# A change to a kernel

A Trainium2 kernel in raw Bass. Each change is traced through the code before it is run; then its result is given, and at the end why.

## The inputs

From the reference program:

~~~python
kernel_name = 'mk_adaln_ffn_d2_seqx_r4_14c0d7'
~~~

The reference program's inputs, by name, type and shape:

~~~text
x: float32 [8, 256, 256]
cond_8: float32 [8, 8]
L0_cond_W_base: float32 [256, 256]
L0_cond_b_base: float32 [256]
L0_cond_As: float32 [8, 16, 256]
L0_cond_Bs: float32 [8, 256, 16]
L0_ffn_ln_g: float32 [256]
L0_ffn_ln_b: float32 [256]
L0_ffn_aw1: float32 [256, 1024]
L0_ffn_ab1: float32 [1024]
L0_ffn_aw2: float32 [1024, 256]
L0_ffn_ab2: float32 [256]
L0_ffn_gate_w: float32 [256, 6]
L0_ffn_gate_b: float32 [6]
L0_ffn_ew1: float32 [6, 256, 512]
L0_ffn_eb1: float32 [6, 512]
L0_ffn_ew2: float32 [6, 512, 256]
L0_ffn_eb2: float32 [6, 256]
L0_ffn_gens: float32 [4, 256, 256]
L0_ffn_gc_w: float32 [512, 1]
L0_ffn_gc_b: float32 [1]
L1_cond_weight: float32 [8, 256, 256]
L1_cond_mask: float32 [256, 256]
L1_cond_bias: float32 [256]
L1_ffn_router_w: float32 [256, 14]
L1_ffn_rms_w: float32 [14, 256]
L1_ffn_w1: float32 [14, 256, 512]
L1_ffn_w2: float32 [14, 512, 256]
L1_ffn_rms_w_s: float32 [2, 256]
L1_ffn_w1_s: float32 [2, 256, 512]
L1_ffn_w2_s: float32 [2, 512, 256]
~~~

## The kernel

This version passes the check below. Parts that the changes do not touch are left out, as marked.

~~~python
import math
from contextlib import ExitStack
import concourse.bass as bass
import numpy as np
from concourse import mybir
F32 = mybir.dt.float32
I32 = mybir.dt.int32
U32 = mybir.dt.uint32
ALU = mybir.AluOpType
ACT = mybir.ActivationFunctionType
AX = mybir.AxisListType
P = 128
B, TOK, D = 8, 256, 256
T = B * TOK
NT = T // P
PER_BATCH = TOK // P
KC = D // P
HID = 512
HC = HID // P
UNIT = KC * HID + HC * D
W2_AT = KC * HID
SLOTS = 16
TOPK = 2
BLK = 512
NBLK = T // BLK
# ... lines 26 to 34 left out
DENSE_BEFORE = (1, 2)
EXPERTS = (6, 14)
DENSE_SLOT = (8, 0)
EXPERT_SLOT = (10, 2)
def routed_tiles(n_experts):
    return (TOPK * T + n_experts * (P - 1)) // P
TILES = tuple(routed_tiles(e) for e in EXPERTS)
# ... lines 42 to 62 left out
for _name, _n in (("ab1", 2 * HC), ("gate_w", KC * EXPERTS[0]),
                  ("router_w", KC * EXPERTS[1]), ("rms", SLOTS * KC)):
# ... lines 65 to 90 left out
class Chain:
    def __init__(self, eng, sem, per):
        self.eng, self.sem, self.per = eng, sem, per
        self.base, self.k = 0, 0
    def start(self, item):
        self.base, self.k = item * self.per, 0
# ... lines 97 to 100 left out
    def wait(self):
        self.eng.wait_ge(self.sem, self.base + self.k)
    def then(self, instruction):
        self.did(instruction)
        self.wait()
def after(eng, sem, step, lag, back, per=1):
# ... lines 107 to 109 left out
def two_layers(nc, x_rows, x_cols, cond, lora, rows, cols, units0, units1, eb1, eb2, gens, gens_t,
               w1c, mask1c, consts, identity2, out):
    ctx = ExitStack()
    with ctx:
# ... lines 114 to 120 left out
        units = sb("units", [P, SLOTS, UNIT])
# ... lines 122 to 126 left out
        scan_on = sb("scan_on", [P, max(EXPERTS), NT])
        row = sb("row", [P, NROWS])
        col = sb("col", [P, NCOLS])
        crep = sb("crep", [P, B])
        c2 = sb("c2", [P, B])
        ring = sb("ring", [P, 4096])
        half = sb("half", [P, 1])
        abel_dot = sb("abel_dot", [P, NT])
        logits = sb("logits", [P, NT, 16])
        top = sb("top", [P, NT, 8])
        top_i = sb("top_i", [P, NT, 8], U32)
        gate_w8 = sb("gate_w8", [P, TOPK, NT])
        pos_i = sb("pos_i", [P, TOPK, NT], I32)
        table = sb("table", [P, 2, max(TILES)], I32)
        small = sb("small", [P, 32])
        small_i = sb("small_i", [P, 12], I32)
        row_sum = sb("row_sum", [P, 2])
        neg_mean = sb("neg_mean", [P, 2])
        sq_sum = sb("sq_sum", [P, 2])
        var = sb("var", [P, 2])
        rstd = sb("rstd", [P, 2])
        inv = sb("inv", [P, NT])
        rot_dot = sb("rot_dot", [P, 2])
        gate = sb("gate", [P, 2])
        def cn(name):
            at, n = CONSTS[name]
            return con[:, at:at + n]
        ident, upper, ones, lane_mask, iota_e, iota_t = (
            cn(n) for n in ("ident", "upper", "ones", "lanes", "iota_e", "iota_t"))
        def r(name):
            at, n = ROWS[name]
            return row[:, at:at + n]
        def cl(name):
            at, n = COLS[name]
            return col[:, at:at + n]
        ab1 = cl("ab1")
# ... lines 163 to 169 stand in the diff
        v, at = cut(at, 2 * D)
        c_row = v.rearrange("p (s d) -> p s d", s=2)
        v, at = cut(at, 2 * D)
        g_row = v.rearrange("p (s d) -> p s d", s=2)
        v, at = cut(at, 2 * D)
        x_t = v.rearrange("p (s k t) -> p s k t", s=2, k=KC)
        v, at = cut(at, 2 * D)
        m_col = v.rearrange("p (s k t) -> p s k t", s=2, k=KC)
        v, at = cut(at, 2 * D)
        less = v.rearrange("p (s d) -> p s d", s=2)
        v, at = cut(at, 2 * D)
        act_junk, dve_junk = v[:, 0:D], v[:, D:2 * D]
        assert at + D <= 4096
        zeros = ring[:, 4096 - D:4096]
        hid_col = ring[:, :].rearrange("p (c t) -> p c t", c=2 * HC)
        at = 0
        q_row = z_all[:, NT - 2:NT, :]
        v, at = cut(at, 2 * D)
        q_col = v.rearrange("p (s k t) -> p s k t", s=2, k=KC)
        v, at = cut(at, 2 * HID)
        q_hidc = v.rearrange("p (s c t) -> p s c t", s=2, c=HC)
        v, at = cut(at, 2 * D)
        q_out = v.rearrange("p (s d) -> p s d", s=2)
        v, at = cut(at, 2 * W2_AT)
        q_w1 = v.rearrange("p (s n) -> p s n", s=2)
        assert at <= 4096
        flat = units[:, :, :].rearrange("p s n -> p (s n)")
        def mats(slot):
            return units[:, slot, :].rearrange("p (g k c) -> p g k c", g=GENS, k=KC)
        A_, AT_, A2_, TR_, PU_, V_ = (mats(s) for s in range(6))
        weff = units[:, 6:8, :].rearrange("p s n -> p (s n)").rearrange("p (b k o) -> p b k o", b=B, k=KC)
        eb1_col = sb("eb1_col", [P, EXPERTS[0] * HC])
        eb2_sb = z_all[:, 0:EXPERTS[0], :].rearrange("p e d -> p (e d)")
        wbot = units[:, 14:16, :].rearrange("p s n -> p (s n)").rearrange("p (b k o) -> p b k o", b=B, k=KC)
        cond_w = [weff, wbot]
        abel = units[:, 6:8, :].rearrange("p s n -> p (s n)").rearrange("p (t d) -> p t d", t=NT)
# ... lines 206 to 221 left out
        for l, (slot, at) in enumerate(((7, EXPERTS[0] * HID - UNIT), (15, 0))):
# ... lines 223 to 238 left out
        s_unit1 = [sem(f"unit1_{i}_loaded") for i in range(SLOTS)]
# ... lines 240 to 268 left out
        s_rms = sem("unit_scaled")
        class Layer:
            pass
        L = []
        for l in range(2):
# ... lines 274 to 293 left out
            y.w1 = sem(f"first_weights_copied{l}")
# ... lines 295 to 334 left out
        EARLY = EXPERTS[0]
        UNITS1_FIRST = (12, 13)
        UNITS1_EARLY = (0, 1, 2, 3, 4, 5)
        UNITS1_LATE = (6, 7, 10, 11, 14, 15)
# ... lines 339 to 345 left out
        def _(sp):
# ... lines 347 to 385 left out
            def routed(l):
                y = L[l]
                all_scattered(sp, y)
                def step(st):
                    if st.has(0):
                        s, t = st.slot(0), st.tile(0)
                        after(sp, y.qt, st, 0, 2)
                        sp.dma_start(q_row[:, s, :], queue[l][bass.ds(t * P, P), :]).then_inc(y.qload[s], 16)
                    if l == 0 and st.i is None and 2 <= st.k < 2 + NWCHUNK:
                        load_masked(st.k - 2)
                    if st.has(STORE_LAG):
                        s, t = st.slot(STORE_LAG), st.tile(STORE_LAG)
                        sp.wait_ge(y.oc, t + 1)
                        sp.dma_start(answer[l][bass.ds(t * P, P), :], q_out[:, s, :]).then_inc(y.ostore[s], 16)
# ... lines 400 to 402 left out
            for s in UNITS1_FIRST:
                sp.dma_start(units[:, s, :], units1[s]).then_inc(s_unit1[s], 16)
# ... lines 405 to 415 left out
            for s in UNITS1_EARLY:
                sp.dma_start(units[:, s, :], units1[s]).then_inc(s_unit1[s], 16)
# ... lines 418 to 421 left out
            for s in (8, 9):
                sp.dma_start(units[:, s, :], units1[s]).then_inc(s_unit1[s], 16)
# ... lines 424 to 426 left out
            for s in UNITS1_LATE:
                if s == SLOTS - 1:
                    sp.wait_ge(L[1].route, ROUTE_STEPS[1])
                sp.dma_start(units[:, s, :], units1[s]).then_inc(s_unit1[s], 16)
            routed(1)
            out_v = out.rearrange("(n p) d -> n p d", p=P)
            def store(st):
                if st.has(0):
# ... lines 435 to 439 left out
                    sp.dma_start(out_v[bass.ds(t, 1), :, :].rearrange("a p d -> (a p) d"),
                                 res[:, bass.ds(t, 1), :].rearrange("p a d -> p (a d)")).then_inc(s_out[s], 16)
# ... lines 442 to 445 left out
        def _(pool):
            nc.gpsimd.memset(half[:, :], -0.5).then_inc(s_zero, 1)
            pool.wait_ge(s_zero, 2)
            def entry(l):
                y, q = L[l], ENTRY_LAG[l]
                powers = Chain(pool, y.pow, POW_STEPS[l])
                def step(st):
# ... lines 453 to 458 left out
                    powers.then(nc.gpsimd.tensor_scalar(var[:, s:s + 1], sq_sum[:, s:s + 1], 1.0 / D,
                                                        (1e-5, 1.1920929e-07)[l], ALU.mult, ALU.add))
                    powers.did(nc.gpsimd.tensor_tensor(rstd[:, s:s + 1], var[:, s:s + 1], half[:, :], ALU.pow))
                    if l == 1:
                        powers.wait()
                        powers.did(nc.gpsimd.tensor_tensor(inv[:, t:t + 1], var[:, s:s + 1], rstd[:, s:s + 1], ALU.mult))
                    if l == 0:
                        pool.wait_ge(s_x[t // GROUP], 16)
                        nc.gpsimd.tensor_tensor(res[:, t, :], c_row[:, s, :], res[:, t, :], ALU.add).then_inc(s_res, 1)
# ... lines 468 to 471 left out
            def scatter(l):
# ... lines 473 to 476 left out
                for t in range(NT):
                    for k in range(TOPK):
                        nc.gpsimd.indirect_dma_start(
                            queue[l], bass.IndirectOffsetOnAxis(pos_i[:, k, t:t + 1].bitcast(U32), 0),
                            z_all[:, t, :], None).then_inc(y.scat[t >= EARLY], 16)
            def mask_weights():
                pool.wait_ge(s_rc, 2)
                nc.gpsimd.tensor_tensor(kron.rearrange("p (b t) -> p b t", t=LANES),
                                        lane_mask.unsqueeze(1).broadcast_to([P, B, LANES]),
                                        crep[:, :].unsqueeze(2).broadcast_to([P, B, LANES]), ALU.mult).then_inc(s_kron, 1)
                pool.wait_ge(s_wc, 32 * NWCHUNK)
                for q in range(NWCHUNK):
                    nc.gpsimd.tensor_tensor(wch[q], wch[q], mch[q], ALU.mult).then_inc(s_wmul, 1)
            def gather(l):
# ... lines 491 to 497 left out
                for t in range(NT):
                    for k in range(TOPK):
                        to = z_all[:, t, :] if k == 0 else second[:, t, :]
                        nc.gpsimd.indirect_dma_start(
                            to, None, answer[l],
                            bass.IndirectOffsetOnAxis(pos_i[:, k, t:t + 1].bitcast(U32), 0)).then_inc(y.gather[t // GROUP], 16)
# ... lines 504 to 512 left out
        def _(act):
# ... lines 514 to 563 left out
            def route_exp(l):
# ... lines 565 to 568 left out
                if l == 1:
                    e = scratch[l][:, 1, 0:NT * EXPERTS[1]]
                    nc.scalar.activation(e, e, ACT.Exp).then_inc(y.expd, 1)
            def ranks(l):
                y = L[l]
                act.wait_ge(y.rank, 2)
                for a, bank in ((4, 1), (5, 0)):
                    n = NT * EXPERTS[l]
                    nc.scalar.copy(scratch[l][:, a, 0:n], ps[bank][:, 0:n]).then_inc(y.ranked, 1)
            def exponentials():
# ... lines 579 to 585 left out
                turns = act.value_load(small_i[0:1, 1:2], min_val=1, max_val=100)
# ... lines 587 to 611 left out
            def dense(l, blocks, after_routed, between=None):
                y = L[l]
                if l == 0 and not after_routed:
                    act.wait_ge(y.norm, NT)
                    act.wait_ge(s_res, NT)
                if after_routed:
                    for s in range(2):
                        act.wait_ge(y.ostore[s], 16 * ((TILES[l] + 1 - s) // 2))
                def one(i):
                    for c in range(2 * HC):
                        if between and c == RANK_AT[l]:
                            between(l)
                        act.wait_ge(y.dh, 2 * HC * i + c + 1)
                        if l == 0 and not after_routed and c == 2 * HC - 1:
                            act.wait_ge(s_qzero[0], 16)
                        if l == 0:
                            nc.scalar.activation(hid_col[:, c, :], ps[HID_BANKS[l][c % 4]][:, :], ACT.Gelu,
                                                 bias=ab1[:, c:c + 1]).then_inc(y.da, 1)
                        else:
                            nc.scalar.activation(hid_col[:, c, :], ps[HID_BANKS[l][c % 4]][:, :], ACT.Silu).then_inc(y.da, 1)
                        if l == 0 and not after_routed and c >= GENS:
                            scale(A_, 7, c - GENS)
                    if between and RANK_AT[l] == 2 * HC:
                        between(l)
                if len(blocks) == 1:
                    one(blocks[0])
                else:
                    with act.Fori(blocks[0], blocks[-1] + 1) as i:
                        one(i)
# ... lines 641 to 643 left out
            dense(0, range(DENSE_BEFORE[0]), False, ranks)
            exponentials()
            routed(0)
            dense(0, range(DENSE_BEFORE[0], NBLK), True)
            entry(1)
            route_exp(1)
            dense(1, [0], False, ranks)
            dense(1, range(1, DENSE_BEFORE[1]), False)
            routed(1)
            dense(1, range(DENSE_BEFORE[1], NBLK), True)
        @block.vector
        def _(dve):
            V = nc.vector
            def prepare():
# ... lines 658 to 663 left out
                V.tensor_scalar(c2[:, :], crep[:, :], 2.0, None, ALU.mult).then_inc(s_prep, 1)
                dve.wait_ge(s_prep, 4)
                for b in range(B):
                    V.tensor_scalar(bsw[:, b, :], bsT, c2[:, b:b + 1], None, ALU.mult).then_inc(s_bsw, 1)
                for b in range(B):
                    dve.wait_ge(s_weffmm, b + 1)
                    V.tensor_tensor(weff[:, b, :, :].rearrange("p k o -> p (k o)"), ps[b % 4][:, :], wbaseT,
                                    ALU.add).then_inc(s_weff, 1)
# ... lines 672 to 674 left out
            def entry(l):
                y, q = L[l], ENTRY_LAG[l]
                stat = Chain(dve, y.stat, ROW_STEPS[l])
                E = EXPERTS[l]
                def step(st):
                    if st.has(q + 2):
# ... lines 681 to 683 left out
                        if l == 0:
                            V.scalar_tensor_tensor(z_all[:, t, :], g_row[:, s, :], rstd[:, s:s + 1], r("ln_b"),
                                                   ALU.mult, ALU.add).then_inc(y.norm, 1)
                        else:
                            V.tensor_scalar(z_all[:, t, :], c_row[:, s, :], rstd[:, s:s + 1], None, ALU.mult
                                            ).then_inc(y.norm, 1)
                    if st.has(q + 4):
                        s, t = st.slot(q + 4), st.tile(q + 4)
                        dve.wait_ge(y.lg, t + 1)
                        if l == 0:
                            V.tensor_tensor(logits[:, t, 0:E], ps[7][:, 0:E], r("gate_b")[:, 0:E], ALU.add).then_inc(y.lgc, 1)
                        else:
                            dve.wait_ge(y.pow, (t + 1) * POW_STEPS[1])
                            V.tensor_scalar(logits[:, t, 0:E], ps[6][:, 0:E], inv[:, t:t + 1], None, ALU.mult).then_inc(y.lgc, 1)
# ... lines 698 to 701 left out
                    if l == 1 and st.has(2):
# ... lines 703 to 705 left out
                        V.scalar_tensor_tensor(res[:, t, :], less[:, s, :], gate[:, s:s + 1], res[:, t, :],
                                               ALU.mult, ALU.add).then_inc(s_x1, 1)
                    if st.has(q):
# ... lines 709 to 713 left out
                        if l == 0:
                            after(dve, s_res, st, q, 2)
                            stat.then(V.scalar_tensor_tensor(c_row[:, s, :], ps[t % 4][:, 0:D], 1.0, r("b_base"),
                                                             ALU.mult, ALU.add, accum_out=row_sum[:, s:s + 1]))
                            stat.then(V.tensor_scalar(neg_mean[:, s:s + 1], row_sum[:, s:s + 1], -1.0 / D, None, ALU.mult))
                            stat.did(V.scalar_tensor_tensor(g_row[:, s, :], c_row[:, s, :], neg_mean[:, s:s + 1], r("ln_g"),
                                                            ALU.add, ALU.mult))
                        else:
                            stat.did(V.tensor_tensor(c_row[:, s, :], ps[3 + s][:, 0:D], r("bias1"), ALU.add))
# ... lines 723 to 729 left out
                    if l == 1 and st.has(1):
# ... lines 731 to 734 left out
                        V.scalar_tensor_tensor(dve_junk, ps[(1, 7)[s]][:, 0:D], 1.0, r("gate_nonabel"),
                                               ALU.mult, ALU.mult, accum_out=rot_dot[:, s:s + 1]).then_inc(s_dot, 1)
# ... lines 737 to 745 left out
            def route(l):
                y, E = L[l], EXPERTS[l]
# ... lines 748 to 770 left out
                ch.then(V.tensor_tensor(both, first, other, ALU.add))
                assert ch.k == BOTH_STEP
                return ch, te, et, both, tot, first, other, cum, e2, den, w_a, w_b
            def queues(l, begun):
                y, E, NQ = L[l], EXPERTS[l], TILES[l]
                ch, te, et, both, tot, first, other, cum, e2, den, w_a, w_b = begun
                dve.wait_ge(y.expd, 1 + l)
                if l == 0:
                    ch.then(V.tensor_scalar(den, e2, 1.0, None, ALU.add))
                    ch.then(V.reciprocal(gate_w8[:, 0, :], den))
                    ch.then(V.tensor_tensor(gate_w8[:, 1, :], e2, gate_w8[:, 0, :], ALU.mult))
                else:
                    ch.then(V.tensor_reduce(den, te(tot), AX.X, ALU.add))
                    ch.then(V.reciprocal(w_a, den))
                    ch.then(V.tensor_tensor(w_b, e2, w_a, ALU.mult))
                    ch.then(V.tensor_tensor(den, w_a, w_b, ALU.add))
                    ch.then(V.tensor_scalar(den, den, 1e-9, None, ALU.add))
                    ch.then(V.reciprocal(e2, den))
                    ch.then(V.tensor_tensor(gate_w8[:, 0, :], w_a, e2, ALU.mult))
                    ch.then(V.tensor_tensor(gate_w8[:, 1, :], w_b, e2, ALU.mult))
                dve.wait_ge(y.ranked, 2)
                in_tile, before = (scratch[l][:, a, 0:NT * E] for a in (4, 5))
                ch.then(V.tensor_copy(et(tot), in_tile.rearrange("p (t e) -> p e t", e=E)))
                ch.then(V.tensor_tensor_scan(cum, scan_on[:, 0:E, :].rearrange("p e t -> p (e t)"), tot, 0.0,
                                             ALU.mult, ALU.add))
                count = et(cum)[:, :, NT - 1:NT].rearrange("p e a -> p (e a)")
                tiles_i, tiles, ends, start = (small_e[:, a, 0:E] for a in range(4))
                tiles_i = tiles_i.bitcast(I32)
                ch.then(V.tensor_scalar(tiles_i, count, float(P - 1), None, ALU.add))
                ch.then(V.tensor_scalar(tiles_i, tiles_i, 7, None, ALU.logical_shift_right))
                ch.then(V.tensor_copy(tiles, tiles_i))
                ch.then(V.tensor_tensor_scan(ends, scan_on[:, 0, 1:2].broadcast_to([P, E]), tiles, 0.0, ALU.mult, ALU.add))
                ch.then(V.tensor_tensor(start, ends, tiles, ALU.subtract))
                ch.then(V.tensor_scalar(start, start, float(P), None, ALU.mult))
                ch.then(V.tensor_tensor(cum, cum, tot, ALU.subtract))
                ch.then(V.tensor_tensor(et(cum), et(cum), start.unsqueeze(2).broadcast_to([P, E, NT]), ALU.add))
                ch.then(V.tensor_tensor(te(tot), te(before), cum.rearrange("p (e t) -> p t e", t=NT), ALU.add))
                for k, v in enumerate((first, other)):
                    ch.then(V.tensor_tensor(te(v), te(v), te(tot), ALU.mult))
                    ch.then(V.tensor_reduce(cum[:, k * NT:(k + 1) * NT], te(v), AX.X, ALU.add))
                    ch.then(V.tensor_copy(pos_i[:, k, :], cum[:, k * NT:(k + 1) * NT]))
                at_or_before = scratch[l][:, 0:3, :].rearrange("p a n -> p (a n)")[:, 0:NQ * E].rearrange("p (q e) -> p q e", e=E)
                ch.then(V.tensor_tensor(at_or_before, iota_t[:, 0:NQ].unsqueeze(2).broadcast_to([P, NQ, E]),
                                        ends.unsqueeze(1).broadcast_to([P, NQ, E]), ALU.is_ge))
                expert = scratch[l][:, 3, 64:64 + NQ]
# ... lines 816 to 822 stand in the diff
                n = GENS // 2
                V.tensor_reduce(small[:, at + half * n * KC:at + (half + 1) * n * KC],
                                v[:, half * n:(half + 1) * n].rearrange("p g k c -> p (g k) c"), AX.X, ALU.add,
                                apply_absolute_value=True).then_inc(s_norm, 1)
            def largest_norms():
                dve.wait_ge(s_norm, 4)
                for power in range(2):
                    at = 4 + power * GENS * KC
                    V.tensor_reduce(small[:, power:power + 1], small[:, at:at + GENS * KC], AX.X, ALU.max).then_inc(s_norm, 1)
            def largest_of_all():
                dve.wait_ge(s_normt, 1)
                V.tensor_reduce(small[0:2, 2:3], ps[5][0:2, 0:P], AX.X, ALU.max).then_inc(s_norm, 1)
                dve.wait_ge(s_norm, NORM_STEPS - 1)
                V.tensor_scalar(small[0:2, 24:26], ident[0:2, 0:2], small[0:2, 2:3], None, ALU.mult).then_inc(s_norm, 1)
            def scaling():
                dve.wait_ge(s_allmax, 1)
                n = Chain(dve, s_norm, 32)
                n.start(0)
                n.k = NORM_STEPS
                e1, e2, t, s1, s2 = (small_i[:, a:a + 1] for a in (4, 5, 0, 2, 3))
                n.then(V.tensor_scalar(small_i[:, 4:6], ps[5][:, 0:2].bitcast(I32), 16, None, ALU.logical_shift_right))
                n.then(V.scalar_tensor_tensor(t, e2, 4.0, e1, ALU.mult, ALU.add))
                n.then(V.tensor_scalar(t, t, LOG_ONE * (9 - 5 * 127) + LOG_SLACK - 1.0, 9.0 * LOG_ONE, ALU.add, ALU.max))
                n.then(V.tensor_scalar(t, t, 60 * 9.0 * LOG_ONE, 57.0, ALU.min, ALU.mult))
                n.then(V.tensor_scalar(small_i[:, 1:2], t, 16, None, ALU.logical_shift_right))
                n.did(V.tensor_scalar(s1, small_i[:, 1:2], -1.0, 127.0, ALU.mult, ALU.add))
                n.then(V.tensor_scalar(s2, small_i[:, 1:2], -2.0, 127.0, ALU.mult, ALU.add))
                n.did(V.tensor_scalar(small_i[:, 7:8], s1, 23, None, ALU.logical_shift_left))
                n.did(V.tensor_scalar(small_i[:, 8:9], s2, 23, None, ALU.logical_shift_left))
                assert n.k == NORM_STEPS + SCALE_STEPS
            def exponentials():
                steps = Chain(dve, s_poly, 64)
                steps.start(0)
                def m(v, g):
                    return v[:, g, :, :].rearrange("p k c -> p (k c)")
                def stt(o, a, c, b):
                    return V.scalar_tensor_tensor(o, a, c, b, ALU.mult, ALU.add)
# ... lines 860 to 862 left out
                    dve.wait_ge(s_scaled, GENS + g + 1)
                    dve.wait_ge(s_id2, 16)
                    steps.did(stt(m(PU_, g), m(A_, g), X1 / X2, m(A2_, g)))
                    steps.then(stt(m(V_, g), m(A_, g), X5 / X6, m(A2_, g)))
                    steps.did(stt(m(V_, g), ident2, X4 / X6, m(V_, g)))
                assert steps.k == POLY_FIRST * GENS
                steps.wait()
                for g in range(GENS):
                    dve.wait_ge(s_prod, GENS + g + 1)
                    steps.did(stt(m(PU_, g), m(A2_, g), X3 / X2, ps[g][:, :]))
                    steps.did(stt(m(V_, g), ps[g][:, :], X7 * X2 / X6, m(V_, g)))
                low = Chain(dve, s_low, 2 * GENS)
                for g in range(GENS):
                    low.did(stt(m(A_, g), m(A2_, g), Y2, m(A_, g)))
                low.wait()
                for g in range(GENS):
                    low.did(V.tensor_tensor(m(A_, g), m(A_, g), ident2, ALU.add))
                low.wait()
                for g in range(GENS):
                    dve.wait_ge(s_prod, 2 * GENS + g + 1)
                    steps.then(stt(m(A_, g), ps[g][:, :], X2 * X6, m(A_, g)))
                turns = dve.value_load(small_i[0:1, 1:2], min_val=1, max_val=100)
                with dve.Fori(0, turns) as i:
                    for g in range(GENS):
                        dve.wait_ge(s_sqp, GENS * i + g + 1)
                        V.tensor_copy(m(A_, g), ps[g][:, :]).then_inc(s_sqc, 1)
                for j in range(2):
                    dve.wait_ge(s_rp, j + 1)
                    V.tensor_copy(m(PU_, j), ps[6 + j][:, :]).then_inc(s_rc, 1)
            def masked_weights():
                for q in range(NWCHUNK):
                    for a in range(2):
                        dve.wait_ge(s_wmm, 2 * q + a + 1)
                        V.tensor_copy(mch[q][:, a * 512:(a + 1) * 512], ps[2 * q + a][:, :]).then_inc(s_wev, 1)
            def routed(l):
                y = L[l]
                top_at = (EXPERT_SLOT[l] + EXPERTS[l] - 1) * UNIT
# ... lines 900 to 911 stand in the diff
                        dve.wait_ge(y.h, t + 1)
                        after(dve, y.o, st, HID_LAG, 2)
                        V.tensor_tensor(q_hidc[:, s, :, :], ps[2 + s][:, :].rearrange("p (c t) -> p c t", c=HC),
                                        eb1_col[:, bass.ds(at, HC)].unsqueeze(2).broadcast_to([P, HC, P]), ALU.add
                                        ).then_inc(y.hb, 1)
                    if l == 1 and st.has(0):
                        s, t = st.slot(0), st.tile(0)
                        dve.wait_ge(y.qt, t + 1)
                        after(dve, y.h, st, 0, 2)
                        V.tensor_copy(q_col[:, s, :, :].rearrange("p k t -> p (k t)"), ps[s][:, 0:D]).then_inc(y.qtc, 1)
                    if st.has(OUT_LAG):
                        s, t = st.slot(OUT_LAG), st.tile(OUT_LAG)
                        if l == 0:
                            at = dve.value_load(table[0:1, 1, bass.ds(t, 1)], min_val=0, max_val=(EXPERTS[0] - 1) * HC)
                        dve.wait_ge(y.o, t + 1)
                        if st.i is not None or st.k - OUT_LAG >= 2:
                            dve.wait_ge(y.ostore[s], 16 * st.turn(OUT_LAG))
                        if l == 0:
                            V.tensor_tensor(q_out[:, s, :], ps[6 + s][:, 0:D], eb2_sb[:, bass.ds(at * (D // HC), D)], ALU.add).then_inc(y.oc, 1)
                        else:
                            V.tensor_copy(q_out[:, s, :], ps[6 + s][:, 0:D]).then_inc(y.oc, 1)
                pipeline(dve, TILES[l], STORE_LAG, step)
            def rotation():
                dve.wait_ge(s_rp, 3)
                V.tensor_copy(rot[:, :, :].rearrange("p k c -> p (k c)"), ps[7][:, :]).then_inc(s_rc, 1)
            def scale_unit(u):
                dve.wait_ge(s_unit1[u], 16)
                for k in range(KC):
                    w = units[:, u, k * HID:(k + 1) * HID]
                    V.tensor_scalar(w, w, rms[:, u, k:k + 1], None, ALU.mult).then_inc(s_rms, 1)
            def add_dense(t):
                dve.wait_ge(L[1].do, t + 1)
                V.tensor_tensor(res[:, t, :], ps[6 + t % 2][:, 0:D], res[:, t, :], ALU.add).then_inc(L[1].doc, 1)
            def mix(t):
                dve.wait_ge(L[0].gather[t // GROUP], 16 * TOPK * GROUP)
                V.tensor_scalar(z_all[:, t, :], z_all[:, t, :], gate_w8[:, 0, t:t + 1], None, ALU.mult).then_inc(s_mixa, 1)
                dve.wait_ge(s_mixa, t + 1)
                V.scalar_tensor_tensor(z_all[:, t, :], second[:, t, :], gate_w8[:, 1, t:t + 1], z_all[:, t, :],
                                       ALU.mult, ALU.add).then_inc(s_mix, 1)
# ... lines 951 to 954 left out
            def add_abel(t):
                y = L[0]
                dabel = Chain(dve, s_dabel, DABEL_STEPS)
                dve.wait_ge(y.do, t + 1)
                V.tensor_tensor(abel[:, t, :], ps[6 + t % 2][:, 0:D], r("ab2"), ALU.add).then_inc(y.doc, 1)
                dve.wait_ge(y.doc, t + 2)
                dabel.start(t)
                dabel.then(V.scalar_tensor_tensor(dense_junk, abel[:, t, :], 1.0, r("gate_abel"),
                                                  ALU.mult, ALU.mult, accum_out=abel_dot[:, t:t + 1]))
                dabel.did(V.tensor_scalar(abel_dot[:, t:t + 1], abel_dot[:, t:t + 1], r("gate_c")[:, 0:1], None, ALU.add))
                dabel.did(V.tensor_tensor(res[:, t, :], abel[:, t, :], res[:, t, :], ALU.add))
            def dense(l, blocks, scaled):
                for i in blocks:
                    for t in range(4 * i, 4 * i + 4):
                        if l == 1:
                            add_dense(t)
                            continue
                        add_abel(t)
                        if i >= NBLK // 2:
                            for m in range(2 * (t - NT // 2), 2 * (t - NT // 2) + 2):
                                mix(m)
                    for u in scaled[i - blocks[0]]:
                        scale_unit(u)
            def final(t, added):
                fin = Chain(dve, s_fin, FINAL_STEPS)
                fin.start(t)
                dve.wait_ge(L[1].gather[t // GROUP], 16 * TOPK * GROUP)
                if added:
                    dve.wait_ge(L[1].doc, t + 2)
                fin.then(V.scalar_tensor_tensor(res[:, t, :], z_all[:, t, :], gate_w8[:, 0, t:t + 1],
                                                res[:, t, :], ALU.mult, ALU.add))
                fin.did(V.scalar_tensor_tensor(res[:, t, :], second[:, t, :], gate_w8[:, 1, t:t + 1],
                                               res[:, t, :], ALU.mult, ALU.add))
            prepare()
            entry(0)
            scaling()
            queues(0, route(0))
            exponentials()
# ... lines 993 to 1003 stand in the diff
            for t in range(NT - GROUP):
                final(t, True)
            for t in range(NT - GROUP, NT):
                final(t, False)
            for t in range(NT - GROUP, NT):
                dve.wait_ge(s_fin, (t + 1) * FINAL_STEPS)
                add_dense(t)
        @block.tensor
        def _(pe):
            mm = nc.tensor.matmul
            def transpose(to, block):
                return nc.tensor.transpose(to, block, ident)
            def keep_awake(n):
                for _ in range(n):
                    mm(ps[4][:, 0:D], zeros[:, 0:P], zeros, start=True, stop=True)
            def layer0_weights():
                pe.wait_ge(s_zero, 2)
                keep_awake(WARM_UP)
                pe.wait_ge(s_cond, 32)
                for b in range(B):
                    pe.wait_ge(s_bsw, b + 1)
                    if b >= 4:
                        pe.wait_ge(s_weff, b - 3)
                    for k in range(KC):
                        i = mm(ps[b % 4][:, k * D:(k + 1) * D], asT[:, k * P:(k + 1) * P], bsw[:, b, :], start=True, stop=True)
                    i.then_inc(s_weffmm, 1)
            def transpose2(bank, rows2, done):
                for k in range(KC):
                    i = transpose(bank[:, k * P:(k + 1) * P], rows2[:, k * P:(k + 1) * P])
                i.then_inc(done, 1)
            def dense_ready(l):
                if l == 0:
                    pe.wait_ge(s_dense0, 32)
                else:
                    pe.wait_ge(s_rms, 2 * KC * 2)
                pe.wait_ge(L[l].ztc, GROUP)
            def dense_chunk(l, i, c):
                u = DENSE_SLOT[l] + c // HC
                for k in range(KC):
                    at = k * HID + (c % HC) * P
                    m = mm(ps[HID_BANKS[l][c % 4]][:, :], units[:, u, at:at + P], znt[:, k, bass.ds(i * BLK, BLK)],
                           start=(k == 0), stop=(k == KC - 1))
                m.then_inc(L[l].dh, 1)
            def dense_quarter(l, part):
                half, k = divmod(part, KC)
                at = slice(half * BLK // 2, (half + 1) * BLK // 2)
                m = mm(ps[HID_BANKS[l][0]][:, at], units[:, DENSE_SLOT[l], k * HID:k * HID + P], znt[:, k, at],
                       start=(k == 0), stop=(k == KC - 1))
                if part == 2 * KC - 1:
                    m.then_inc(L[l].dh, 1)
            def entry(l):
                y, q = L[l], ENTRY_LAG[l]
                E = EXPERTS[l]
                def step(st):
                    if st.has(q + 4):
                        t = st.tile(q + 4)
                        pe.wait_ge(y.ztc, t + 1)
                        after(pe, y.lgc, st, q + 4, 1)
                        for k in range(KC):
                            i = mm(ps[(7, 6)[l]][:, 0:E], znt[:, k, t * P:(t + 1) * P], router[l][:, k, :],
                                   start=(k == 0), stop=(k == KC - 1))
                        i.then_inc(y.lg, 1)
                    if st.has(q + 3):
                        t = st.tile(q + 3)
                        pe.wait_ge(y.norm, t + 1)
                        after(pe, y.ztc, st, q + 3, 1)
                        transpose2(ps[(6, 5)[l]], z_all[:, t, :], y.zt)
                    if st.has(q):
                        s, t = st.slot(q), st.tile(q)
                        if l == 0:
                            pe.wait_ge(s_xt[t // GROUP], 16)
                            pe.wait_ge(s_weff, B)
                            after(pe, y.stat, st, q, 4, ROW_STEPS[l])
                            bank = ps[t % 4]
                        else:
# ... lines 1079 to 1126 left out
            def rank(l):
                y, n = L[l], NT * EXPERTS[l]
# ... lines 1129 to 1144 left out
            def exponentials():
# ... lines 1146 to 1156 left out
                for g in range(GENS):
                    pe.wait_ge(s_poly, 3 * GENS + 2 * g + 2)
                    pe.wait_ge(s_trc, GENS + g + 1)
                    product(ps[g], TR_[:, g], V_[:, g]).then_inc(s_prod, 1)
                for g in range(GENS):
                    pe.wait_ge(s_poly, 5 * GENS + g + 1)
                    turned(ps[4 + g], A_[:, g]).then_inc(s_tr, 1)
                turns = pe.value_load(small_i[0:1, 1:2], min_val=1, max_val=100)
                with pe.Fori(0, turns) as i:
                    for g in range(GENS):
                        pe.wait_ge(s_sqtc, GENS * i + g + 1)
                        product(ps[g], AT_[:, g], A_[:, g]).then_inc(s_sqp, 1)
                    for g in range(GENS):
                        pe.wait_ge(s_sqc, GENS * i + g + 1)
                        turned(ps[4 + g], A_[:, g]).then_inc(s_sqt, 1)
                pe.wait_ge(s_sqtc, GENS * turns + GENS)
                product(ps[6], A_[:, 1], AT_[:, 0]).then_inc(s_rp, 1)
                product(ps[7], AT_[:, 2], A_[:, 3]).then_inc(s_rp, 1)
            def masked_weights():
                pe.wait_ge(s_kron, 1)
                pe.wait_ge(L[0].oc, TILES[0])
                product(ps[7], PU_[:, 0], PU_[:, 1]).then_inc(s_rp, 1)
                for q in range(NWCHUNK):
                    pe.wait_ge(s_wmul, q + 1)
                    for a in range(2):
                        if q == NWCHUNK - 1 and a == 1:
                            pe.wait_ge(s_rc, 3)
                        mm(ps[2 * q + a][:, :], kron, wch[q][:, a * 512:(a + 1) * 512], start=True, stop=True
                           ).then_inc(s_wmm, 1)
                pe.wait_ge(s_wev, 2 * NWCHUNK)
            def routed(l):
                y = L[l]
                top_at = (EXPERT_SLOT[l] + EXPERTS[l] - 1) * UNIT
                def unit_of(t):
                    return pe.value_load(table[0:1, 0, bass.ds(t, 1)], min_val=EXPERT_SLOT[l] * UNIT, max_val=top_at)
                def step(st):
# ... lines 1193 to 1199 stand in the diff
                                i = mm(ps[2 + s][:, c * P:(c + 1) * P], q_w1[:, s, k * HID + c * P:k * HID + (c + 1) * P],
                                       q_col[:, s, k, :], start=(k == 0), stop=(k == KC - 1))
                        i.then_inc(y.h, 1)
                    if st.has(0):
                        s, t = st.slot(0), st.tile(0)
                        pe.wait_ge(y.qload[s], 16 * (st.turn(0) + 1))
                        after(pe, y.qtc, st, 0, 2)
                        transpose2(ps[s], q_row[:, s, :], y.qt)
                    if st.has(OUT_LAG):
                        s, t = st.slot(OUT_LAG), st.tile(OUT_LAG)
                        at = unit_of(t)
                        if l == 0 and st.i is None and t == 0:
                            pe.wait_ge(s_rc, 2)
                        pe.wait_ge(y.ha, t + 1)
                        after(pe, y.oc, st, OUT_LAG, 2)
                        for c in range(HC):
                            i = mm(ps[6 + s][:, 0:D], q_hidc[:, s, c, :], flat[:, bass.ds(at + W2_AT + c * D, D)],
                                   start=(c == 0), stop=(c == HC - 1))
                        i.then_inc(y.o, 1)
# ... lines 1219 to 1225 stand in the diff
            def dense(l, blocks, between=None):
                y = L[l]
                if l == 0 and blocks[0] == 0:
                    pe.wait_ge(s_norm, NORM_STEPS + 1)
                pe.wait_ge(y.ztc, NT)
                def one(i, first=0):
                    for c in range(first, 2 * HC):
                        if between and c == RANK_AT[l]:
                            between(l)
                        if c >= 4:
                            pe.wait_ge(y.da, 2 * HC * i + c - 3)
                        dense_chunk(l, i, c)
                    if between and RANK_AT[l] == 2 * HC:
                        between(l)
                    for j in range(4):
                        pe.wait_ge(y.doc, 1 + 4 * i + max(j - 1, 0))
                        for c in range(2 * HC):
                            u = DENSE_SLOT[l] + c // HC
                            if j == 0:
                                pe.wait_ge(y.da, 2 * HC * i + c + 1)
                            at = W2_AT + (c % HC) * D
                            m = mm(ps[6 + j % 2][:, 0:D], hid_col[:, c, j * P:(j + 1) * P], units[:, u, at:at + D],
                                   start=(c == 0), stop=(c == 2 * HC - 1))
                        m.then_inc(y.do, 1)
                if len(blocks) == 1:
                    one(blocks[0], (3, 1)[l] if blocks[0] == 0 else 0)
                else:
                    with pe.Fori(blocks[0], blocks[-1] + 1) as i:
                        one(i)
                pe.wait_ge(y.doc, 1 + 4 * (blocks[-1] + 1))
            layer0_weights()
            pe.wait_ge(s_weff, B)
            pe.wait_ge(s_small, 32)
            entry(0)
            dense(0, range(DENSE_BEFORE[0]), rank)
            exponentials()
            routed(0)
            masked_weights()
            dense(0, range(DENSE_BEFORE[0], NBLK))
            pe.wait_ge(s_wbot, 16 * B)
            entry(1)
            dense(1, [0], rank)
            dense(1, range(1, DENSE_BEFORE[1]))
            routed(1)
            dense(1, range(DENSE_BEFORE[1], NBLK))
# ... lines 1271 to 1276 left out
        at, n = CONSTS[name]
# ... lines 1278 to 1282 left out
def kernel(**inputs):
# ... lines 1284 to 1288 left out
    def unit(w1, w2):
        return np.concatenate([chunks(w1), chunks(w2)], axis=1)
    x = a["x"]
    aw1, aw2 = a["L0_ffn_aw1"], a["L0_ffn_aw2"]
    units0 = [unit(aw1[:, h * HID:(h + 1) * HID], aw2[h * HID:(h + 1) * HID]) for h in range(2)]
    units0 += [unit(a["L0_ffn_ew1"][e], a["L0_ffn_ew2"][e]) for e in range(EXPERTS[0])]
    units1 = [unit(a["L1_ffn_w1_s"][e], a["L1_ffn_w2_s"][e]) for e in range(2)]
    units1 += [unit(a["L1_ffn_w1"][e], a["L1_ffn_w2"][e]) for e in range(EXPERTS[1])]
    rms = np.concatenate([a["L1_ffn_rms_w_s"], a["L1_ffn_rms_w"]])
# ... lines 1298 to 1303 left out
    parts = {"ab1": chunks(a["L0_ffn_ab1"][:, None]), "gate_w": chunks(a["L0_ffn_gate_w"]),
             "router_w": chunks(a["L1_ffn_router_w"]), "rms": rms.reshape(SLOTS, KC, P).transpose(2, 0, 1).reshape(P, -1)}
# ... lines 1306 to 1338 left out
~~~

## The check

Each version is built for the chip and then run in the instruction-level simulator with its race detector on. The run must end, and the outputs must be finite and agree with the reference within bounds. A version can fail by a data race, a semaphore race, a deadlock, NaN or inf, wrong values, a read of memory that it has not written, or a refusal by the build. The simulator fills memory that was never written with NaN and refuses most reads of bytes that still belong to an earlier tile.

## Change 1, to the kernel above

~~~diff
--- before.py
+++ after.py
@@ -163,7 +163,8 @@
         dense_junk = r("ln_g")
         router = [cl("gate_w").rearrange("p (k e) -> p k e", k=KC),
                   cl("router_w").rearrange("p (k e) -> p k e", k=KC)]
-        rms = cl("rms").rearrange("p (s k) -> p s k", k=KC)
+        rms_flat = cl("rms")
+        rms = rms_flat.rearrange("p (s k) -> p s k", k=KC)
         def cut(at, n):
             return ring[:, at:at + n], at + n
         at = 0
@@ -816,7 +817,8 @@
                 ch.then(V.tensor_reduce(expert, at_or_before, AX.X, ALU.add))
                 ch.then(V.tensor_scalar(expert, expert, float(E - 1), None, ALU.min))
                 ch.then(V.tensor_scalar(table[:, 0, 0:NQ], expert, float(UNIT), float(EXPERT_SLOT[l] * UNIT), ALU.mult, ALU.add))
-                ch.then(V.tensor_scalar(table[:, 1, 0:NQ], expert, float(HC), None, ALU.mult))
+                step_of, base = ((HC, 0), (KC, EXPERT_SLOT[1] * KC))[l]
+                ch.then(V.tensor_scalar(table[:, 1, 0:NQ], expert, float(step_of), float(base), ALU.mult, ALU.add))
                 assert ch.k == ROUTE_STEPS[l], ch.k
             def norms(v, half, at, loaded, value):
                 dve.wait_ge(loaded, value)
@@ -900,12 +902,22 @@
                 if l == 0:
                     dve.wait_ge(s_eb, 32)
                     dve.wait_ge(s_units0, 96)
+                else:
+                    for u in range(EXPERT_SLOT[1], SLOTS):
+                        dve.wait_ge(s_unit1[u], 16)
                 def step(st):
                     if st.has(W1_LAG):
                         s, t = st.slot(W1_LAG), st.tile(W1_LAG)
                         at = dve.value_load(table[0:1, 0, bass.ds(t, 1)], min_val=EXPERT_SLOT[l] * UNIT, max_val=top_at)
                         after(dve, y.h, st, W1_LAG, 2)
-                        V.tensor_copy(q_w1[:, s, :], flat[:, bass.ds(at, W2_AT)]).then_inc(y.w1, 1)
+                        if l == 0:
+                            V.tensor_copy(q_w1[:, s, :], flat[:, bass.ds(at, W2_AT)]).then_inc(y.w1, 1)
+                        else:
+                            at_rms = dve.value_load(table[0:1, 1, bass.ds(t, 1)], min_val=EXPERT_SLOT[1] * KC,
+                                                    max_val=(EXPERT_SLOT[1] + EXPERTS[1] - 1) * KC)
+                            for k in range(KC):
+                                V.tensor_scalar(q_w1[:, s, k * HID:(k + 1) * HID], flat[:, bass.ds(at + k * HID, HID)],
+                                                rms_flat[:, bass.ds(at_rms + k, 1)], None, ALU.mult).then_inc(y.w1, 1)
                     if l == 0 and st.has(HID_LAG):
                         s, t = st.slot(HID_LAG), st.tile(HID_LAG)
                         at = dve.value_load(table[0:1, 1, bass.ds(t, 1)], min_val=0, max_val=(EXPERTS[0] - 1) * HC)
@@ -993,11 +1005,11 @@
             routed(0)
             rotation()
             masked_weights()
-            dense(0, range(DENSE_BEFORE[0], NBLK), [UNITS1_FIRST, UNITS1_EARLY[0:2], UNITS1_EARLY[2:6]])
+            dense(0, range(DENSE_BEFORE[0], NBLK), [(), UNITS1_EARLY[0:2], ()])
             entry(1)
             queues(1, route(1))
             dense_begun(1)
-            dense(1, range(DENSE_BEFORE[1]), [(8, 9) + UNITS1_LATE[0:2], UNITS1_LATE[2:]])
+            dense(1, range(DENSE_BEFORE[1]), [(), ()])
             routed(1)
             for i in range(DENSE_BEFORE[1], NBLK - 1):
                 dense(1, [i], [()])
@@ -1193,7 +1205,7 @@
                     if st.has(HID_LAG):
                         s, t = st.slot(HID_LAG), st.tile(HID_LAG)
                         pe.wait_ge(y.qtc, t + 1)
-                        pe.wait_ge(y.w1, t + 1)
+                        pe.wait_ge(y.w1, (t + 1) * (1, KC)[l])
                         after(pe, y.hb if l == 0 else y.ha, st, HID_LAG, 2)
                         for c in range(HC):
                             for k in range(KC):
@@ -1219,7 +1231,8 @@
                 if l == 0:
                     pe.wait_ge(s_units0, 96)
                 else:
-                    pe.wait_ge(s_rms, SLOTS * KC)
+                    for u in range(EXPERT_SLOT[1], SLOTS):
+                        pe.wait_ge(s_unit1[u], 16)
                     pe.wait_ge(y.ranked, 2)
                 pipeline(pe, TILES[l], STORE_LAG, step)
                 pe.wait_ge(y.oc, TILES[l])
~~~

### Trace

1. Hunks in order.
 - (a) Names `rms_flat = cl("rms")`, the flat [P, 32] view; `rms` becomes its rearranged form.
 - (b) `queues`: row 1 of `table` gets a scale and a base per layer, still one chain step.
 - (c) DVE `routed`: layer 1 waits on `s_unit1[2..15]`. Its copy into `q_w1` becomes KC `tensor_scalar` instructions scaled by `rms_flat`, each incrementing `y.w1`.
 - (d) DVE main order: the `scaled` lists shrink to `[(), UNITS1_EARLY[0:2], ()]` for layer 0 and `[(), ()]` for layer 1. This touches `s_rms` and `units`.
 - (e) PE `routed`: the `y.w1` wait is multiplied by (1, KC)[l].
 - (f) PE `routed`: for layer 1, the wait on `s_rms` at `SLOTS * KC` becomes waits on `s_unit1[2..15]`.

2. Hunk (a). KC = D // P = 2 and SLOTS = 16, so `rms` holds 32 columns in order slot*2 + k. The host packs `rms.reshape(SLOTS, KC, P).transpose(2, 0, 1)`, with the two shared units first, then the 14 experts. Flat column slot*KC + k is therefore the old `rms[:, slot, k]`. `scale_unit` still finds `rms[:, u, k:k+1]`. No bytes move.

3. Hunk (b). For l = 0 the pair is (HC, 0), and HC = 4: value 4e + 0, as before. For l = 1 it is (2, 4): value 2e + 4. Expert 0 gives 4, which is slot 2 column 0; expert 13 gives 30, which is slot 15. The clamp `float(E - 1)` with `ALU.min` limits e to 13. The chain advances by one `ch.then` in both versions, so `assert ch.k == ROUTE_STEPS[l]` sees the same count.

4. Hunk (c), indices. `at_rms` has min 4 and max (2 + 14 - 1) * 2 = 30; with k = 1 it reads column 31, the last of 32. `at` is (e + 2) * UNIT, and `at + k * HID` with length 512 covers W1 rows 0..1023 of the unit, since W2_AT = 1024. The destinations are `q_w1[:, s, 0:512]` and `[512:1024]`, the same bytes the old copy covered. The [P, 1] scalar is a per-partition operand in SBUF, which the Trainium skill allows for a Vector instruction.

5. Hunks (c) and (e), counts. For tile 0 the DVE adds 2 to `y.w1` and PE waits (0+1)*2 = 2. For tile 1 it adds to 4 and PE waits 4. For a middle tile t = 20 the count is 42 and the wait is 42. At the last tile, TILES[1] - 1, the wait is 2 * TILES[1], exactly the total. Slot reuse is guarded by `after(dve, y.h, st, W1_LAG, 2)`, which precedes both writes. The two writes touch disjoint halves, so neither needs the other's completion.

6. Hunks (c) and (f), load waits. The range is 2..15. SP's printed loads are `UNITS1_FIRST` (12, 13), `UNITS1_EARLY` (0 to 5), (8, 9) and `UNITS1_LATE` (6, 7, 10, 11, 14, 15): all sixteen slots, each adding 16 to its own semaphore once. Waiting for 16 on each is satisfiable on its own. Slot 15 waits on `L[1].route` at `ROUTE_STEPS[1]`; the DVE finishes `queues(1, route(1))` before its `routed(1)`, so that load is not behind the DVE's new wait. What else SP waits on in lines 405 to 426 is left out.

7. Hunk (f), what the removed PE wait carried. It stood for loaded and scaled expert units. PE in `routed(1)` reads W1 from `q_w1`, ordered by `y.w1`, and W2 straight from `flat[:, bass.ds(at + W2_AT + c * D, D)]`. W2 was never scaled: `scale_unit` only covers `k * HID:(k + 1) * HID` for k < 2. The new `s_unit1` waits cover the DMA for W2.

8. Hunk (d), numerical question: is any unit now unscaled where it must be scaled? Shared units sit at `DENSE_SLOT[1]` = 0, slots 0 and 1, and `UNITS1_EARLY[0:2]` = (0, 1) are still scaled in place. The experts 2..15 are scaled on copy. Every unit gets its factor once.

9. Hunk (d), counting `s_rms`. The only printed increment is in `scale_unit`: one per k, so 2 per unit. Before, the layer 0 lists gave (12, 13) for 4, then (0, 1) to 8, then four more units to 16; layer 1's lists brought it to 28 and 32, matching the old `SLOTS * KC`. That closing sum of 32 shows that no other increment was needed. Afterwards the calls are: block 1 none, block 2 units 0 and 1, block 3 none; layer 1 none. The final value is 2 * KC = 4.

10. Who else waits on `s_rms`? `dense_ready` prints `pe.wait_ge(s_rms, 2 * KC * 2)` for l = 1, which is 8. That number fits the old order: 12 and 13 first, then 0 and 1, hence four units at KC each. The diff does not alter this line. The counter stops at 4, so the wait at 8 can never be met.

11. Is `dense_ready(1)` reached? Its call is not printed (lines 1079 to 1144 are left out). PE `dense(1, [0], rank)` starts with `first` = (3, 1)[1] = 1, so chunk 0 must have been issued earlier, through `dense_chunk` or `dense_quarter`. Nothing else printed in PE `dense` waits for units 0 and 1 to be scaled, so `dense_ready` is the guard that the early chunk has to use. With `EXPERTS` scaling gone, nothing later raises the count.

12. Following the stop: PE blocks before or in the layer 1 start, in front of `dense(1, [0], rank)`. No `L[1].do` follows, so DVE waits in `add_dense` at `dve.wait_ge(L[1].do, t + 1)` at the latest, and ACT waits in `dense(1, [0], False, ranks)` on `y.dh`. Neither of them can raise `s_rms`. The engines run separate streams joined by semaphores only, so there is no way out.

13. Remaining place: DVE writes of `units` 0 and 1 in place still follow `dve.wait_ge(s_unit1[u], 16)`. Nothing found there changes the order of faults.

14. Weighing. The new indexing, the scaled copy and the `y.w1` counts hold together. The wait for 8 on a semaphore that now ends at 4 is certain on every schedule once `dense_ready(1)` runs, and it comes before the new routed code of layer 1. The unseen part is the call itself, which the printed start indices make close to necessary. The forecast is a hang of the tensor engine at the layer 1 dense start.

Verdict before the run: it deadlocks (chance of passing: 4 in 100).

### Result

The version deadlocked.

~~~text
DeadlockException: Deadlock detected!
simulate(): machine quiescent with 17 timeline(s) still parked — deadlock:
  core 0 I-1520: parked on SemWait { wait: SyncWait { sync_type: semaphore, id: 207, ant_name: Some("z_transposed1"), wait_mode: sem_ge_imm, wait_value: Some(15), wait_reg: None }, receive_overhead_ns: 8 }
  core 0 I-242: parked on SemWait { wait: SyncWait { sync_type: semaphore, id: 212, ant_name: Some("route_steps1"), wait_mode: sem_ge_imm, wait_value: Some(36), wait_reg: None }, receive_overhead_ns: 0 }
  core 0 I-3172: parked on SemWait { wait: SyncWait { sync_type: semaphore, id: 209, ant_name: Some("logits_product1"), wait_mode: sem_ge_imm, wait_value: Some(14), wait_reg: None }, receive_overhead_ns: 11 }
[cut]
~~~

## Trying a fix

Step 10 found it: `dense_ready(1)` wants `s_rms` at 8, and only 4 arrive. The printed, cut message shows waits downstream: I-1520 `z_transposed1` 15, I-242 `route_steps1` 36, I-3172 `logits_product1` 14. The wait must count units 0 and 1 only: 2 * KC.

~~~diff
--- before.py
+++ after.py
@@ -1048,5 +1048,5 @@
                     pe.wait_ge(s_dense0, 32)
                 else:
-                    pe.wait_ge(s_rms, 2 * KC * 2)
+                    pe.wait_ge(s_rms, 2 * KC)
                 pe.wait_ge(L[l].ztc, GROUP)
             def dense_chunk(l, i, c):
~~~

Units 0 and 1, the only ones the dense part of layer 1 reads, give exactly four increments before the DVE enters `entry(1)`, so a wait for 4 is met and still covers both in-place scalings. The risk is a left-out wait on `s_rms`, or a fault in the new routed code that the hang hid. The table writes remain ordered before PE through `y.doc` and `y.w1`, so a pass is likely. Chance of passing: 88 in 100.

The patched version passed the check.

The run confirms that a wait for `2 * KC` can be met and that, in the simulator, it still keeps the dense matmuls of layer 1 behind the scaling of slots 0 and 1; the patched version was not run on a chip. No further fault showed. The patch cures the fault, adds no order and gives up nothing of the change. Refilling the `scaled` lists instead would scale the expert units twice.

## Why change 1 failed

A `wait_ge` passes only if the increments reach its value, and in the printed code only `scale_unit` raises `s_rms`, once per `k`. In the passing kernel, units 12, 13, 0 and 1 were all scaled before the Vector engine began `entry(1)`, which met the wait. A chip would hang too (not run): the Trainium skill's page on debugging hangs lists unsatisfiable semaphore waits as a cause.

The trace in hindsight. The forecast of a deadlock was right. Steps 9 and 10 decided it, but step 9 is false in one number: "layer 1's lists brought it to 28 and 32". Each list held four units, so the old count went from 16 to 24, then 32. Step 12 is likely false in "ACT waits in `dense(1, [0], False, ranks)` on `y.dh`": ACT is likely still held in `entry(1)`, as the Vector engine is. Step 4 is false in the words "W1 rows 0..1023": W1 has D = 256 rows, and the slices cover elements 0 to 1023 of the unit on each partition. Step 11 rested on left-out lines for the call of `dense_ready(1)`; the message puts the stop during `entry(1)`, so the call likely sits there. The cut message prints no wait on `s_rms`; that lowering this one wait lets the version pass shows that `dense_ready(1)` runs and that its wait was the one never met. The patched version keeps the new copy, its indices and its counts, and it passed.

To carry over. When a change removes some producers of a counting semaphore, recount its final total and compare it with every remaining wait on it, including waits in functions that the diff leaves alone.
